# A change to a kernel

A Trainium2 kernel in Tile for eight cores. Each change is traced through the code before it is run; then its result is given, and at the end why.

## The inputs

From the reference program:

~~~python
kernel_name = 'mk_flamingo_gated_d2_seqx_r8_4fc3f5'
~~~

The reference program's inputs, by name, type and shape, before any split over the cores:

~~~text
x: bfloat16 [16, 128, 128]
ctx_1024: bfloat16 [16, 120, 128]
g_xattn: bfloat16 [2]
g_ffn: bfloat16 [2]
L0_xattn_Wq: bfloat16 [128, 128]
L0_xattn_bq: bfloat16 [128]
L0_xattn_Wk: bfloat16 [128, 128]
L0_xattn_bk: bfloat16 [128]
L0_xattn_Wv: bfloat16 [128, 128]
L0_xattn_bv: bfloat16 [128]
L0_xattn_Wo: bfloat16 [128, 128]
L0_xattn_bo: bfloat16 [128]
L0_ffn_norm_scale: bfloat16 [128]
L0_ffn_wg: bfloat16 [128, 16]
L0_ffn_bg: bfloat16 [16]
L0_ffn_w1: bfloat16 [16, 128, 256]
L0_ffn_b1: bfloat16 [16, 256]
L0_ffn_w2: bfloat16 [16, 128, 128]
L0_ffn_b2: bfloat16 [16, 128]
L1_xattn_Wq: bfloat16 [128, 128]
L1_xattn_bq: bfloat16 [128]
L1_xattn_Wk: bfloat16 [128, 128]
L1_xattn_bk: bfloat16 [128]
L1_xattn_Wv: bfloat16 [128, 128]
L1_xattn_bv: bfloat16 [128]
L1_ffn_W_exp: bfloat16 [128, 512]
L1_ffn_b_exp: bfloat16 [512]
L1_ffn_up_weights: bfloat16 [9, 256, 2, 2]
L1_ffn_up_bias: bfloat16 [512]
L1_ffn_down_weights: bfloat16 [9, 256, 2, 2]
L1_ffn_W_con: bfloat16 [512, 128]
L1_ffn_b_con: bfloat16 [128]
L1_ffn_down_bias: bfloat16 [128]
~~~

## The kernel

This version passes the check below. Parts that the changes do not touch are left out, as marked.

~~~python
import math
import numpy as np
import ml_dtypes
import concourse.bass as bass
from concourse import mybir
ACTF = mybir.ActivationFunctionType
ALU = mybir.AluOpType
AX = mybir.AxisListType
F32 = mybir.dt.float32
BF16 = mybir.dt.bfloat16
CORES = ("core_a", "core_b", "hbm")
S, M, D, E = 128, 120, 128, 16
EPS = 1e-5
BIG = 3.0e38
def input_shard_spec():
    return {"x": (CORES, None, None), "ctx_1024": (CORES, None, None)}
C_ID = 0
C_MASK = 128
C_EROW = 132
C_N = 136
# ... lines 21 to 41 left out
def kernel(tc, ins, outs):
# ... lines 43 to 52 left out
    ):
        def prep(shape=(128, 512), dt=F32, tag="prep"):
            return ps.tile(list(shape), dt, name=tag, bufs=2 if tag in ("big0", "big1") else 1)
        def small(b, shape=(128, 512), dt=F32):
            return ps.tile(list(shape), dt, name=f"small{b}", bufs=1)
        def big(b, shape=(128, 512)):
            return ps.tile(list(shape), F32, name=f"big{b}", bufs=2)
        def sb(b, shape, dt, name, bufs=1):
            return a.tile(list(shape), dt, name=f"{name}_{b}", bufs=bufs)
        def tile(name, shape, dt=BF16):
            return w.tile(list(shape), dt, name=name)
        def load(t, src, eng=nc.sync):
            eng.dma_start(out=t, in_=src)
        row = lambda n: ins[n].rearrange("(r d) -> r d", d=128)
        colv = lambda n: ins[n].rearrange("(r p) -> p r", p=128)
        x_in = tile("x_in", [128, 2, 128])
        ct = tile("ct", [128, C_N])
        wk, wq, wv, wo = [tile(n, [128, 128]) for n in ("wk", "wq", "wv", "wo")]
        ctx = tile("ctx", [128, 2, 128])
        cols = tile("cols", [128, 14])
        brow = tile("brow", [1, 3, 128])
        gat = tile("gat", [128, 4])
# ... lines 75 to 79 left out
        zs = tile("zs", [64, 28, 128])
        ut = tile("ut", [64, 16 * 127])
        dt_ = tile("dt_", [64, 16 * 127])
        uv = tile("uv", [128, 2, 2, 4])
        dv = tile("dv", [128, 2, 2, 4])
        wexp = tile("wexp", [128, 512])
        wcon = tile("wcon", [128, 4, 128])
        wq1, wk1, wv1 = [tile(n, [128, 128]) for n in ("wq1", "wk1", "wv1")]
        brow2 = tile("brow2", [2, 128])
        upw = ins["L1_ffn_up_weights"].rearrange("k q a b -> k (q a b)")
        dnw = ins["L1_ffn_down_weights"].rearrange("k q a b -> k (q a b)")
        uoff = [16 * (2 ** k - 1) for k in range(7)]
        doff = [sum(2 ** (10 - q) for q in range(k)) for k in range(7)]
        w1d = ins["L0_ffn_w1"].rearrange("e h d -> h e d")
        ones = tile("ones", [128, 128])
        nc.vector.memset(ones[:], 1.0)
        hot = tile("hot", [128, 512])
        nc.gpsimd.memset(hot[:], 1.0)
        def heat(n, cols=256):
            heater = prep((128, 512), F32, "spare")
            for _ in range(n):
                nc.tensor.matmul(heater[:, 0:cols], hot[:, 0:128], hot[:, 0:cols], start=True, stop=True)
        load(x_in[:], ins["x"].rearrange("b s d -> s b d"))
        load(ct[:], cst[:, :])
        load(wk[:], ins["L0_xattn_Wk"][:, :])
        load(ctx[:M], ins["ctx_1024"].rearrange("b s d -> s b d"))
        load(wq[:], ins["L0_xattn_Wq"][:, :])
        load(cols[:, 1:2], colv("L0_xattn_bk"))
# ... lines 108 to 156 stand in the diff
            load(brow2[0:1], row("L1_ffn_b_con"))
            load(brow2[1:2], row("L1_ffn_down_bias"))
        mhalf = tile("mhalf", [128, 2], F32)
        nc.vector.memset(mhalf[:], -0.5)
        epsv = tile("epsv", [128, 2], F32)
        nc.vector.memset(epsv[:, 0:1], EPS)
        nc.vector.memset(epsv[:, 1:2], EPS * EPS / (1.0 + EPS))
        warm = tile("warm", [128, 4], F32)
        nc.scalar.activation(warm[:, 0:1], mhalf[:, 0:1], ACTF.Exp)
        negm = [tile(f"negm{b}", [128, 4, 32]) for b in range(2)]
        lpad = [tile(f"lpad{b}", [128, 20], F32) for b in range(2)]
        vaug = [tile(f"vaug{b}", [128, E, 9]) for b in range(2)]
        for b in range(2):
# ... lines 170 to 175 stand in the diff
            st = sb(b, [128, 6], F32, "st" + tag)
            mv = sb(b, [128, 2], F32, "mv" + tag)
            v = sb(b, [128, n], F32, "v" + tag)
            nc.vector.bn_stats(st[:], xt)
            nc.vector.bn_aggr(mv[:], st[:])
            nc.vector.tensor_tensor(v[:], mv[:, 1:2].broadcast_to([128, n]), epsv[:, 0:n], ALU.add)
            return mv, v
        def rpow(b, v, tag, n=1):
            r = sb(b, [128, n], F32, "r" + tag)
            nc.gpsimd.tensor_tensor(r[:], v[:], mhalf[:, 0:n], ALU.pow)
            return r
        def center(b, xt, mv, r, tag):
            xn = sb(b, [128, 128], BF16, "xn" + tag)
            nc.vector.tensor_scalar(xn[:], xt, mv[:, 0:1], r, op0=ALU.subtract, op1=ALU.mult)
            return xn
        def tsmall(b, t):
            p = small(b, (128, 128), BF16)
            transpose(p[:], t[:])
            return p
        x1, base, x2, x3 = [None] * 2, [None] * 2, [None] * 2, [None] * 2
        wT = tile("wT", [128, 4, 128])
        vec = tile("vec", [128, 3], F32)
        ctxT = tile("ctxT", [128, 2, M])
        kbd = [tile(f"kbd{b}", [128, 4, M]) for b in range(2)]
        tg = tile("tg", [128, 4], F32)
        mask = ct[:, C_MASK:C_MASK + 4].unsqueeze(2).broadcast_to([128, 4, M])
        mv, v, r1, xn1, xnT, qT = [None] * 2, [None] * 2, [None] * 2, [None] * 2, [None] * 2, [None] * 2
        for b in range(2):
            mv[b], v[b] = ln_stats(b, x_in[:, b], "1")
            r1[b] = rpow(b, v[b], "1")
        heat(6, 512)
        pw = prep((128, 128), BF16)
        transpose(pw[:], wk[:])
        nc.vector.tensor_copy(wT[:, 0], pw[:])
        for b in range(2):
            xn1[b] = center(b, x_in[:, b], mv[b], r1[b][:], "1")
        pc = prep((128, 2, 128), BF16, "big1")
        for b in range(2):
            nc.tensor.transpose(pc[:, b, 0:M], ctx[:M, b], ct[:M, C_ID:C_ID + M])
        nc.scalar.copy(ctxT[:], pc[:, :, 0:M])
        p = tsmall(0, xn1[0])
        xnT[0] = sb(0, [128, 128], BF16, "xnT")
        nc.scalar.copy(xnT[0][:], p[:])
        pw = prep((128, 128), BF16)
        transpose(pw[:], wq[:])
        nc.scalar.copy(wT[:, 1], pw[:])
        pk = prep((128, 2, M), F32, "big1")
        nc.tensor.matmul(pk[:], wT[:, 0], ctxT[:], start=True, stop=True)
        p = tsmall(1, xn1[1])
        xnT[1] = sb(1, [128, 128], BF16, "xnT")
        nc.scalar.copy(xnT[1][:], p[:])
        nc.vector.tensor_copy(vec[:, 0:2], cols[:, 0:2])
        nc.vector.scalar_tensor_tensor(kbd[0][:], pk[:, 0].unsqueeze(1).broadcast_to([128, 4, M]), vec[:, 1:2], mask,
# ... lines 229 to 237 stand in the diff
            return pq
        def query(b, pq):
            qT[b] = sb(b, [128, 128], BF16, "qT")
            nc.vector.tensor_scalar(qT[b][:], pq[:], vec[:, 0:1], 8.0 ** -0.5, op0=ALU.add, op1=ALU.mult)
        def max_mm(b, j, tag):
            rr = slice(32 * j, 32 * j + 32)
            s1 = prep((128, 4, M), F32, tag)
            nc.tensor.matmul(s1[:].rearrange("p i k -> p (i k)"), qT[b][rr], kbd[b][rr].rearrange("p i k -> p (i k)"),
                             start=True, stop=True)
            return s1
        def max_red(b, j, s1):
            nc.vector.tensor_reduce(negm[b][:, j, 0:4], s1[:], axis=AX.X, op=ALU.max, negate=True)
        nT, pT = [None] * 2, [None] * 2
        def max_t(b, eng):
            pn = tsmall(b, negm[b][:].rearrange("p j c -> p (j c)").unsqueeze(1)[:, 0])
            nT[b] = sb(b, [128, 128], BF16, "nT")
            (nc.scalar.copy if eng else nc.vector.tensor_copy)(nT[b][:], pn[:])
            pT[b] = sb(b, [128, 4, 4, 128], BF16, "pT")
        def prob_mm(b, js, tags):
            s2 = [prep((128, 512), F32, t) for t in tags]
            for i in range(4):
                for j, s in zip(js, s2):
                    rr = slice(32 * j, 32 * j + 32)
                    o = s[:M, i * 128:i * 128 + 128]
                    nc.tensor.matmul(o, kbd[b][rr, i], qT[b][rr], start=True, stop=False)
                    nc.tensor.matmul(o, ct[rr, C_EROW + i:C_EROW + i + 1].broadcast_to([32, M]), nT[b][rr],
                                     start=False, stop=True)
            return s2
        def prob_exp(b, j, s):
            nc.scalar.activation(pT[b][:M, j].rearrange("p i q -> p (i q)"), s[:M], ACTF.Exp)
        po = [None] * 2
        def pv_mm(b, hs):
            if hs[0] == 0:
                po[b] = small(b, (128, E, 9))
            for h in hs:
                nc.tensor.matmul(po[b][:, h], pT[b][:M, h // 4, h % 4], vaug[b][:M, h], start=True, stop=True)
        obs = [None] * 2
        def attn_o(b):
            rec = sb(b, [128, E], F32, "rec")
            nc.vector.reciprocal(rec[:], po[b][:, :, 8])
            ob = obs[b] = sb(b, [128, E, 8], BF16, "ob")
            nc.vector.tensor_tensor(ob[:], po[b][:, :, 0:8], rec[:].unsqueeze(2).broadcast_to([128, E, 8]), ALU.mult)
        def attn_w(b):
            pot = small(b, (128, 128), BF16)
            transpose(pot[:], obs[b][:].rearrange("p h d -> p (h d)"))
            oT = sb(b, [128, 128], BF16, "oT")
            nc.vector.tensor_copy(oT[:], pot[:])
            px = small(b, (128, 128))
            nc.tensor.matmul(px[:], oT[:], wT[:, 3], start=True, stop=True)
            return px
# ... lines 288 to 347 stand in the diff
        dgu = tile("dgu", [128, 4, 4, 128])
        dgd = tile("dgd", [128, 4, 4, 128])
        def diag_u(j, eng):
            eng.tensor_tensor(dgu[:, j], ident4,
                              cu[:, j // 2, j % 2].rearrange("p a b -> p (a b)").unsqueeze(2).broadcast_to([128, 4, 128]),
                              ALU.mult)
        def diag_d(i, eng):
# ... lines 355 to 372 stand in the diff
                src = ut[0:nn, uoff[k]:uoff[k] + 16 * lo].rearrange("n (j r w c) -> n c j w r", j=4, w=2, c=2)
# ... lines 374 to 392 stand in the diff
            v2 = sb(b, [128, 2], F32, "v2")
            r2[b] = sb(b, [128, 2], F32, "r2")
            nc.vector.bn_stats(st[:], x1[b][:])
            nc.vector.bn_aggr(mv2[b][:], st[:])
            nc.vector.tensor_tensor(v2[:], mv2[b][:, 1:2].broadcast_to([128, 2]), epsv[:], ALU.add)
            nc.gpsimd.tensor_tensor(r2[b][:, 1:2], v2[:, 1:2], mhalf[:, 0:1], ALU.pow)
            return v2
        def ln2_p(b, v2):
            nc.gpsimd.tensor_tensor(r2[b][:, 0:1], v2[:, 0:1], mhalf[:, 0:1], ALU.pow)
        def ln2_b(b):
            xn = center(b, x1[b][:], mv2[b], r2[b][:, 1:2], "2")
            return tsmall(b, xn)
        def ln2_c(b, p, eng):
            if eng:
                nc.scalar.activation(xn2T[b][:], p[:], ACTF.Copy, scale=vec[:, 2:3])
# ... lines 408 to 424 stand in the diff
            th[b] = sb(b, [128, 16], F32, "th")
            nc.scalar.activation(th[b][:], lpad[b][:, 0:16], ACTF.Tanh, bias=nmx[b][:], scale=0.5)
        def router_c(b, pg):
            nc.vector.tensor_copy(gT[b][:], pg[:])
            gscr = nc.dram_tensor(f"gscr{b}", [16, 128], BF16)
            nc.sync.dma_start(out=gscr[:, :], in_=gT[b][:])
            nc.sync.dma_start(out=gbc[b][:], in_=gscr[:, :].rearrange("(a e) t -> a e t", a=1).broadcast_to([128, 16, 128]))
        def ffn_base_a(b):
            xf = sb(b, [128, 128], F32, "xf")
            nc.gpsimd.tensor_scalar(xf[:], x1[b][:], mv2[b][:, 0:1], r2[b][:, 0:1], op0=ALU.subtract, op1=ALU.mult)
            return xf
        def ffn_base_b(b, xf):
            base[b] = tile(f"base{b}", [128, 128], F32)
            nc.vector.scalar_tensor_tensor(base[b][:], xf[:], tg[:, 2:3], x1[b][:], op0=ALU.mult, op1=ALU.add)
        py, vs = [None] * 2, [[None] * 4 for _ in range(2)]
        hs, sas, ubs = {}, {}, {}
        cycle = ["big0", "big1", "prep", "big0", "big1", "spare"]
        turn = [0]
        def bank(shape=(128, 512), dt=F32):
# ... lines 444 to 456 stand in the diff
                                 start=False, stop=(ei == 3))
        def h_all(b, q):
            h_bias(b, q)
            for c in range(2):
                h_mm(b, q, c)
        def silu(b, q):
            sas[b, q] = sb(b, [128, 512], BF16, "sa", 2)
            nc.scalar.activation(sas[b, q][:], hs[b, q][0][:], ACTF.Silu, scale=1.702)
        def lin(b, q):
            ubs[b, q] = sb(b, [128, 512], BF16, "ub", 2)
            nc.scalar.copy(ubs[b, q][:], hs[b, q][1][:])
        def glu(b, q):
            sc = sb(b, [128, 512], BF16, "sc", 2)
            nc.vector.tensor_scalar(sc[:], sas[b, q][:], kclamp, 1.0 / 1.702, op0=ALU.min, op1=ALU.mult)
            u = sb(b, [128, 512], BF16, "u", 2)
            nc.vector.tensor_scalar(u[:], ubs[b, q][:], -6.0, 8.0, op0=ALU.max, op1=ALU.min)
            vs[b][q] = sb(b, [128, 512], BF16, "v", 4)
            nc.vector.tensor_tensor(vs[b][q][:], sc[:], u[:], ALU.mult)
        def moe_y0(b):
            py[b] = small(b, (128, 128))
            nc.tensor.matmul(py[b][:], gT[b][:], b2[:], start=True, stop=False)
        ss = {}
        def moe_s(b, q, eng=nc.vector):
            ss[b, q] = sb(b, [128, 512], BF16, "s", 4)
            eng.tensor_tensor(ss[b, q][:], vs[b][q][:], gbc[b][:, 4 * q:4 * q + 4].rearrange("p e t -> p (e t)"), ALU.mult)
        def moe_y(b, q, last=False):
            for ei in range(4):
# ... lines 484 to 490 stand in the diff
            for k in ks:
                lo = 2 ** k
                t = tile(f"g{k}", [128, 4, 2, lo])
                g = fus[:, 0:8].rearrange("p (j l) -> p j l", j=4) if k == 1 else gcur[0]
                nc.gpsimd.tensor_tensor(
                    t[:], fus[:, fuo[k]:fuo[k] + 8 * lo].rearrange("p (j w l) -> p j w l", j=4, w=2),
                    g.unsqueeze(2).broadcast_to([128, 4, 2, lo]), ALU.mult)
                gcur[0] = t[:].rearrange("p j w l -> p j (w l)")
        def router_b1(b):
            dn = sb(b, [128, 16], F32, "dn")
            nc.vector.tensor_scalar(dn[:], th[b][:], -1.0, 1.0, op0=ALU.mult, op1=ALU.add)
            nu = sb(b, [128, 16], F32, "nu")
            nc.vector.scalar_tensor_tensor(nu[:], th[b][:], 1.0, sel[b][:], op0=ALU.add, op1=ALU.mult)
# ... lines 504 to 507 left out
            nc.vector.scalar_tensor_tensor(gs[:], nu[:], 1.0, rd[:], op0=ALU.mult, op1=ALU.mult, accum_out=sm[:])
# ... lines 509 to 511 left out
            nc.vector.tensor_scalar(gb[:], gs[:], rs[:], None, op0=ALU.mult)
            return gb
        def router_b2(b, gb):
# ... lines 515 to 600 stand in the diff
            nc.scalar.copy(v1[:M], pv1[:M])
        fds = tile("fds", [128, 1016])
        fdo = [sum(2 ** (9 - q) for q in range(k)) for k in range(7)]
        def sel_down():
            fd = [bank((128, 512)), bank((128, 504))]
            for k in range(7):
# ... lines 607 to 609 left out
                for rw in range(2):
                    nc.tensor.matmul(dst.rearrange("p (n c) -> p n c", c=2), zs[0:r, 14 + 2 * k + rw], src[:, rw],
                                     start=(rw == 0), stop=(rw == 1))
            nc.scalar.copy(fds[:, 0:512], fd[0][:])
            nc.scalar.copy(fds[:, 512:1016], fd[1][:])
        hcur = [fds[:, fdo[6]:fdo[6] + 8]]
        def path_down():
            for k in range(5, -1, -1):
                nn = 2 ** (8 - k)
                t = tile(f"h{k}", [128, nn, 2])
                nc.gpsimd.tensor_tensor(
                    t[:], fds[:, fdo[k]:fdo[k] + 2 * nn].rearrange("p (n c) -> p n c", c=2),
                    hcur[0].unsqueeze(2).broadcast_to([128, nn, 2]), ALU.mult)
                hcur[0] = t[:].rearrange("p n c -> p (n c)")
        def coef_down():
            d7 = dv[:, 0].rearrange("p n (w c) -> p w n c", w=2)
            d8 = dv[:, 1].rearrange("p n (w c) -> p w n c", w=2)
            for i1 in range(2):
                nc.gpsimd.tensor_tensor(cd[:, i1], d7, d8[:, i1].unsqueeze(3).broadcast_to([128, 2, 2, 2]), ALU.mult)
# ... lines 629 to 635 left out
        def fold_up_t():
            pe = bank((128, 4, 128), BF16)
            for j in range(4):
                transpose(pe[:, j], wexp[:, j * 128:j * 128 + 128])
            nc.scalar.copy(wexpT[:], pe[:])
        def fold_up_a():
            pp_ = bank((128, 4, 128))
            pgb = bank((128, 4))
            for j in range(4):
                nc.tensor.matmul(pp_[:, j], gcur[0][:, j], wexpT[:, j], start=True, stop=True)
                nc.tensor.matmul(pgb[:, j:j + 1], gcur[0][:, j], cols[:, 9 + j:10 + j], start=True, stop=True)
            nc.scalar.copy(PT[:], pp_[:])
            nc.scalar.copy(gb_[:], pgb[:])
        def fold_up_b():
            pwu = bank()
            for j in range(4):
                nc.tensor.matmul(pwu[:], PT[:, j], dgu[:, j].rearrange("p i o -> p (i o)"), start=(j == 0), stop=(j == 3))
            nc.scalar.copy(wup[:].rearrange("p j o -> p (j o)"), pwu[:])
        def fold_up_c():
            tb = tile("tb", [128, 4, 4], F32)
            nc.gpsimd.tensor_tensor(tb[:], cu[:].rearrange("p a b c d -> p (c d) (a b)"),
                                    gb_[:].unsqueeze(1).broadcast_to([128, 4, 4]), ALU.mult)
            t1 = tile("tb1", [128, 4, 2], F32)
            nc.gpsimd.tensor_tensor(t1[:], tb[:, :, 0:2], tb[:, :, 2:4], ALU.add)
            t2 = tile("tb2", [128, 4], F32)
            nc.gpsimd.tensor_tensor(t2[:], t1[:, :, 0], t1[:, :, 1], ALU.add)
            nc.gpsimd.tensor_tensor(ubias[:], t2[:], cols[:, 5:9], ALU.add)
        def fold_down_a():
            pwc = bank((128, 4, 128))
            for j in range(4):
                for i in range(4):
                    nc.tensor.matmul(pwc[:, j], dgd[:, i, j], wcon[:, i], start=(i == 0), stop=(i == 3))
            nc.scalar.copy(wc[:], pwc[:])
        def fold_down_b():
            pwd = bank((128, 4, 128))
            h = hcur[0].rearrange("p (j i) -> p j i", j=4)
# ... lines 672 to 735 stand in the diff
            prT = sb(b, [128, 128], BF16, "prT")
            nc.vector.tensor_copy(prT[:M], pp[:M])
            rs = sb(b, [128, 1], F32, "rs1")
# ... lines 739 to 745 stand in the diff
            x3[b] = tile(f"x3_{b}", [128, 128], F32)
            nc.vector.scalar_tensor_tensor(x3[b][:], pos[:], rg[:], x2[b][:], op0=ALU.mult, op1=ALU.add)
            mv_, v_ = ln_stats(b, x3[b][:], "4")
            st4[b] = mv_, rpow(b, v_, "4")
        every = [tile(f"every{b}", [128, 8, 128]) for b in B2]
        mine = [tile(f"mine{b}", [128, 128]) for b in B2]
        ubT = tile("ubT", [128, 128])
        nc.gpsimd.memset(ubT[:], 0.0)
# ... lines 754 to 764 stand in the diff
            p = tsmall(b, center(b, x3[b][:], st4[b][0], st4[b][1][:], "4"))
            xT = sb(b, [128, 128], BF16, "xT4")
            nc.vector.tensor_copy(xT[:], p[:])
            return xT
        def ffn_up(b, xT):
            for i in range(4):
                nc.tensor.matmul(ph[b][:, i * 128:i * 128 + 128], wup[:, i], xT[:], start=False, stop=(i == 3))
            gl[b] = sb(b, [128, 4, 128], BF16, "gl")
            nc.scalar.activation(gl[b][:].rearrange("p i t -> p (i t)"), ph[b][:], ACTF.Gelu)
        def ffn_down(b):
            pf = small(b, (128, 128))
            nc.tensor.matmul(pf[:], ones[0:2, 0:128], brow2[:], start=True, stop=False)
# ... lines 777 to 797 stand in the diff
        xT1 = ffn_t(1)
        ffn_up(1, xT1)
        ffn_down(0)
        ffn_down(1)
        od = out.rearrange("(r t) (u v) d -> t r u (v d)", t=2, v=8)
        with tc.collective(replica_groups=[list(range(8))], shared_outs=[every[0][:], every[1][:]], sems=2) as cc:
            incs = []
            for b in B2:
                incs.append(cc.remote_dma_broadcast_einops(every[b][:], mine[b][:], remote_sem=cc.sems[b],
# ... lines 807 to 811 left out
~~~

## The check

Each version is built for the chip and then run in the instruction-level simulator with its race detector on. The run must end, and the outputs must be finite and agree with the reference within bounds. A version can fail by a data race, a semaphore race, a deadlock, NaN or inf, wrong values, a read of memory that it has not written, or a refusal by the build. The simulator fills memory that was never written with NaN and refuses most reads of bytes that still belong to an earlier tile. Tile gives a tile its slot at its first write; tiles of one tag take their slots in the order in which the code first writes them, while other ready work may be reordered; a deadlock over slots is found when the kernel is built.

## Change 1, to the kernel above

~~~diff
--- before.py
+++ after.py
@@ -108,49 +108,52 @@
         load(cols[:, 0:1], colv("L0_xattn_bq"))
         load(wv[:], ins["L0_xattn_Wv"][:, :])
         load(wo[:], ins["L0_xattn_Wo"][:, :])
+        load(wk1[:], ins["L1_xattn_Wk"][:, :])
+        load(wq1[:], ins["L1_xattn_Wq"][:, :])
+        load(cols[:, 4:5], colv("L1_xattn_bk"))
+        load(cols[:, 3:4], colv("L1_xattn_bq"))
         load(gat[:, 0:2], ins["g_xattn"].rearrange("(a e) -> a e", a=1).broadcast_to([128, 2]))
         load(gat[:, 2:4], ins["g_ffn"].rearrange("(a e) -> a e", a=1).broadcast_to([128, 2]))
         load(cols[:, 13:14], colv("L0_xattn_bv"))
         load(brow[:, 1], row("L0_xattn_bo"))
+        load(wv1[:], ins["L1_xattn_Wv"][:, :])
+        load(brow[:, 2], row("L1_xattn_bv"))
         for t in range(2):
             load(uv[:, t], upw[7 + t].rearrange("(n o f) -> o n f", n=2, f=4))
         zsd = csel[:, :].rearrange("p (z q) -> p z q", q=128)
         load(zs[:, 0:14], zsd[:, 0:14])
-        for k in range(7):
+        def up_load(k, eng):
             f = 4 * 2 ** k
             nn = 2 ** (6 - k)
             load(ut[0:nn, uoff[k]:uoff[k] + 4 * f].rearrange("n (j f) -> n j f", j=4),
-                 upw[k].rearrange("(j n f) -> n j f", j=4, f=f))
+                 upw[k].rearrange("(j n f) -> n j f", j=4, f=f), eng)
+        for k in range(3):
+            up_load(k, nc.sync)
         load(cols[:, 2:3], colv("L0_ffn_norm_scale"))
-        b1z = tile("b1z", [128, 256])
+        b1z = tile("b1z", [64, 256])
         nc.vector.memset(b1z[:], 0.0)
-        load(b1z[0:16], ins["L0_ffn_b1"][:, :])
+        for c in range(2):
+            load(b1z[32 * c:32 * c + 16], ins["L0_ffn_b1"][:, :])
         load(wg[:], ins["L0_ffn_wg"][:, :])
         load(bg[:], ins["L0_ffn_bg"].rearrange("(a e) -> a e", a=1).broadcast_to([128, 16]))
         load(w1[:, 0:4], w1d[:, 0:4])
         load(w1[:, 4:10], w1d[:, 4:10])
         load(w1[:, 10:16], w1d[:, 10:16])
+        for t in range(2):
+            load(dv[:, t], dnw[7 + t].rearrange("(n o f) -> o n f", n=2, f=4))
         load(b2[:], ins["L0_ffn_b2"][:, :])
-        load(zs[:, 14:28], zsd[:, 14:28])
         load(w2[:], ins["L0_ffn_w2"].rearrange("e h d -> h e d"))
-        load(wk1[:], ins["L1_xattn_Wk"][:, :])
-        load(wq1[:], ins["L1_xattn_Wq"][:, :])
-        load(wv1[:], ins["L1_xattn_Wv"][:, :])
         def down_load(k, eng):
             r = 2 ** k
             nn = 2 ** (8 - k)
             load(dt_[0:r, doff[k]:doff[k] + 4 * nn].rearrange("r (n f) -> r n f", n=nn),
                  dnw[k].rearrange("(n r f) -> r n f", n=nn, f=4), eng)
-        down_load(5, nc.sync)
-        down_load(6, nc.sync)
         load(wexp[:], ins["L1_ffn_W_exp"][:, :])
-        load(cols[:, 3:4], colv("L1_xattn_bq"))
-        load(cols[:, 4:5], colv("L1_xattn_bk"))
-        load(brow[:, 2], row("L1_xattn_bv"))
+        load(zs[:, 14:28], zsd[:, 14:28])
+        for k in range(1, 7):
+            down_load(k, nc.sync)
         def late_loads():
             load(cols[:, 9:13], colv("L1_ffn_b_exp"))
-            for t in range(2):
-                load(dv[:, t], dnw[7 + t].rearrange("(n o f) -> o n f", n=2, f=4))
             load(wcon[:], ins["L1_ffn_W_con"].rearrange("(j o) d -> o j d", j=4))
         def last_loads():
             load(cols[:, 5:9], colv("L1_ffn_up_bias"))
@@ -170,6 +173,8 @@
             nc.gpsimd.memset(negm[b][:], 0.0)
             nc.gpsimd.memset(vaug[b][:], 1.0)
             nc.gpsimd.memset(lpad[b][:], BIG)
+        for k in (6, 5, 4):
+            up_load(k, nc.gpsimd)
         def transpose(outp, in_, k=128):
             nc.tensor.transpose(outp, in_, ct[:k, C_ID:C_ID + k])
         def ln_stats(b, xt, tag, n=1):
@@ -229,9 +234,8 @@
                                        op0=ALU.add, op1=ALU.mult)
         kT1 = tile("kT1", [128, M])
         nc.scalar.activation(kT1[:], pk[:, 1], ACTF.Identity, bias=vec[:, 1:2])
+        up_load(3, nc.gpsimd)
         nc.gpsimd.tensor_tensor(kbd[1][:], kT1[:].unsqueeze(1).broadcast_to([128, 4, M]), mask, ALU.mult)
-        for k in range(2):
-            down_load(k, nc.gpsimd)
         def query_mm(b):
             pq = small(b, (128, 128))
             nc.tensor.matmul(pq[:], wT[:, 1], xnT[b][:], start=True, stop=True)
@@ -288,60 +292,6 @@
         def attn_x(b, px):
             x1[b] = tile(f"x1_{b}", [128, 128], F32)
             nc.vector.scalar_tensor_tensor(x1[b][:], px[:], tg[:, 0:1], xr[:, b], op0=ALU.mult, op1=ALU.add)
-        pq0 = query_mm(0)
-        pq1 = query_mm(1)
-        query(0, pq0)
-        heat(1)
-        s = {}
-        s[0, 0] = max_mm(0, 0, "big0")
-        s[0, 1] = max_mm(0, 1, "big0")
-        max_red(0, 0, s[0, 0])
-        query(1, pq1)
-        max_red(0, 1, s[0, 1])
-        pw = prep((128, 2, 128), BF16)
-        transpose(pw[:, 0], wv[:])
-        transpose(pw[:, 1], wo[:])
-        nc.scalar.copy(wT[:, 2:4], pw[:])
-        nc.scalar.activation(tg[:], gat[:], ACTF.Tanh)
-        heat(1, 512)
-        s[0, 2] = max_mm(0, 2, "big0")
-        pv = prep((128, 2, 128), F32)
-        for b in range(2):
-            nc.tensor.matmul(pv[:M, b], ctxT[:, b], wT[:, 2], start=True, stop=True)
-            nc.scalar.copy(vaug[b][:M, :, 0:8], pv[:M, b].rearrange("p (h d) -> p h d", d=8))
-        max_red(0, 2, s[0, 2])
-        heat(1, 512)
-        s[0, 3] = max_mm(0, 3, "big0")
-        max_red(0, 3, s[0, 3])
-        s[1, 0] = max_mm(1, 0, "big1")
-        s[1, 1] = max_mm(1, 1, "big1")
-        pb = prep((128, 128))
-        nc.tensor.matmul(pb[:], cols[:, 13:14].broadcast_to([128, 128]), wT[:, 3], start=True, stop=False)
-        nc.tensor.matmul(pb[:], ones[0:1, 0:128], brow[:, 1], start=False, stop=True)
-        tgo = tile("tgo", [128, 128], F32)
-        nc.scalar.activation(tgo[:], pb[:], ACTF.Copy, scale=tg[:, 0:1])
-        xr = tile("xr", [128, 2, 128], F32)
-        for b in range(2):
-            nc.gpsimd.tensor_tensor(xr[:, b], tgo[:], x_in[:, b], ALU.add)
-        for k in range(2, 5):
-            down_load(k, nc.gpsimd)
-        heat(1, 512)
-        max_t(0, 1)
-        max_red(1, 0, s[1, 0])
-        s[1, 2] = max_mm(1, 2, "big1")
-        max_red(1, 1, s[1, 1])
-        e0 = prob_mm(0, range(4), ("big0", "big0", "spare", "prep"))
-        s[1, 3] = max_mm(1, 3, "big1")
-        max_red(1, 2, s[1, 2])
-        max_red(1, 3, s[1, 3])
-        for j in range(4):
-            prob_exp(0, j, e0[j])
-        max_t(1, 0)
-        e1 = prob_mm(1, range(2), ("big1", "big1"))
-        pv_mm(0, range(0, 16))
-        e1 += prob_mm(1, (2, 3), ("big0", "big0"))
-        for j in range(4):
-            prob_exp(1, j, e1[j])
         ident4 = ct[:, C_ID:C_ID + 128].unsqueeze(1).broadcast_to([128, 4, 128])
         cu = tile("cu", [128, 2, 2, 2, 2])
         cd = tile("cd", [128, 2, 2, 2, 2])
@@ -355,18 +305,20 @@
             eng.tensor_tensor(dgd[:, i], ident4,
                               cd[:, i // 2, i % 2].rearrange("p a b -> p (a b)").unsqueeze(2).broadcast_to([128, 4, 128]),
                               ALU.mult)
-        for j1 in range(2):
-            for j0 in range(2):
-                nc.gpsimd.tensor_tensor(
-                    cu[:, j1, j0],
-                    uv[:, 1].rearrange("p i0 (i1 c) -> p c i1 i0", c=2)[:, j1],
-                    uv[:, 0].rearrange("p n (i0 c) -> p n c i0", c=2)[:, j1, j0].unsqueeze(1).broadcast_to([128, 2, 2]),
-                    ALU.mult)
-        diag_u(0, nc.gpsimd)
-        fu = [prep((128, 504), F32, "prep"), prep((128, 512), F32, "spare")]
+        def coef_up():
+            for j1 in range(2):
+                for j0 in range(2):
+                    nc.gpsimd.tensor_tensor(
+                        cu[:, j1, j0],
+                        uv[:, 1].rearrange("p i0 (i1 c) -> p c i1 i0", c=2)[:, j1],
+                        uv[:, 0].rearrange("p n (i0 c) -> p n c i0", c=2)[:, j1, j0].unsqueeze(1).broadcast_to([128, 2, 2]),
+                        ALU.mult)
+        fu = [None, None]
         fuo = [8 * (2 ** k - 1) for k in range(7)]
         fus = tile("fus", [128, 1016])
         def sel_up(ks):
+            if ks[0] == 0:
+                fu[0], fu[1] = prep((128, 504), F32, "big0"), prep((128, 512), F32, "big0")
             for k in ks:
                 nn, lo = 2 ** (6 - k), 2 ** k
                 dst = fu[1][:, 0:512] if k == 6 else fu[0][:, fuo[k]:fuo[k] + 8 * lo]
@@ -374,19 +326,14 @@
                 for c in range(2):
                     nc.tensor.matmul(dst.rearrange("p (j w r) -> p j w r", j=4, w=2), zs[0:nn, 2 * k + c], src[:, c],
                                      start=(c == 0), stop=(c == 1))
-        attn_o(0)
-        sel_up(range(4))
-        px0 = attn_w(0)
-        sel_up((4,))
-        attn_x(0, px0)
-        sel_up((5, 6))
-        nc.scalar.copy(fus[:, 0:504], fu[0][:])
-        nc.scalar.copy(fus[:, 504:1016], fu[1][:])
         xn2T = [tile(f"xn2T{b}", [128, 128]) for b in range(2)]
         gT = [tile(f"gT{b}", [16, 128]) for b in range(2)]
         gbc = [tile(f"gbc{b}", [128, E, 128]) for b in range(2)]
         mv2, r2 = [None] * 2, [None] * 2
-        nc.vector.tensor_scalar(vec[:, 2:3], cols[:, 2:3], (1.0 + EPS) ** -0.5, None, op0=ALU.mult)
+        def moe_const():
+            nc.vector.tensor_scalar(vec[:, 2:3], cols[:, 2:3], (1.0 + EPS) ** -0.5, None, op0=ALU.mult)
+            b1o = b1z[32:48, 1:256:2]
+            nc.vector.tensor_scalar(b1o, b1o, 1.0, None, op0=ALU.add)
         def ln2_a(b):
             st = sb(b, [128, 6], F32, "st2")
             mv2[b] = sb(b, [128, 2], F32, "mv2")
@@ -408,17 +355,22 @@
             else:
                 nc.vector.tensor_scalar(xn2T[b][:], p[:], vec[:, 2:3], None, op0=ALU.mult)
         nmx, sel, th = [None] * 2, [None] * 2, [None] * 2
-        def router_a(b):
+        def router_l(b):
             pl = small(b, (128, 16))
             nc.tensor.matmul(pl[:], xn2T[b][:], wg[:], start=True, stop=True)
+            return pl
+        mx = [None] * 2
+        def router_a(b, pl):
             lp = lpad[b]
             nc.vector.tensor_tensor(lp[:, 0:16], pl[:], bg[:], ALU.add)
-            mx = sb(b, [128, 8], F32, "mx")
-            nc.vector.max(mx[:], lp[:])
+            mx[b] = sb(b, [128, 8], F32, "mx")
+            nc.vector.max(mx[b][:], lp[:])
             nmx[b] = sb(b, [128, 1], F32, "nmx")
-            nc.vector.tensor_scalar(nmx[b][:], mx[:, 4:5], -0.5, None, op0=ALU.mult)
+            nc.vector.tensor_scalar(nmx[b][:], mx[b][:, 4:5], -0.5, None, op0=ALU.mult)
+        def router_s(b):
+            lp = lpad[b]
             rep = sb(b, [128, 20], F32, "rep")
-            nc.vector.match_replace(rep[:], mx[:], lp[:], -BIG)
+            nc.vector.match_replace(rep[:], mx[b][:], lp[:], -BIG)
             sel[b] = sb(b, [128, 16], F32, "sel")
             nc.vector.tensor_tensor(sel[b][:], rep[:, 0:16], lp[:, 0:16], ALU.not_equal)
         def router_t(b):
@@ -444,13 +396,12 @@
             turn[0] += 1
             return prep(shape, dt, cycle[(turn[0] - 1) % 6])
         def h_bias(b, q):
-            hs[b, q] = []
-            for c in range(2):
-                h = bank()
-                nc.tensor.matmul(h[:], b1z[:, c:256:2],
-                                 ct[:, C_ID + 4 * q:C_ID + 4 * q + 4].unsqueeze(2).broadcast_to([128, 4, 128]),
+            hs[b, q] = [bank(), bank()]
+            for c, h in enumerate(hs[b, q]):
+                o = C_ID + 32 * c + 4 * q
+                nc.tensor.matmul(h[:], b1z[32 * c:32 * c + 32, c:256:2],
+                                 ct[32 * c:32 * c + 32, o:o + 4].unsqueeze(2).broadcast_to([32, 4, 128]),
                                  start=True, stop=False)
-                hs[b, q].append(h)
         def h_mm(b, q, c):
             for ei in range(4):
                 nc.tensor.matmul(hs[b, q][c][:, ei * 128:ei * 128 + 128], w1[:, 4 * q + ei, c:256:2], xn2T[b][:],
@@ -484,7 +435,7 @@
                 nc.tensor.matmul(py[b][:], ss[b, q][:, ei * 128:ei * 128 + 128], w2[:, 4 * q + ei],
                                  start=False, stop=(last and ei == 3))
         def moe_x(b):
-            x2[b] = tile(f"x2_{b}", [128, 128], F32)
+            x2[b] = tile(f"x2_{b}", [128, 128])
             nc.vector.scalar_tensor_tensor(x2[b][:], py[b][:], tg[:, 2:3], base[b][:], op0=ALU.mult, op1=ALU.add)
         gcur = [None]
         def path_up(ks):
@@ -515,86 +466,42 @@
             pg = small(b, (16, 128), BF16)
             transpose(pg[:], gb[:])
             return pg
-        v20 = ln2_a(0)
-        b1o = b1z[0:16, 1:256:2]
-        nc.vector.tensor_scalar(b1o, b1o, 1.0, None, op0=ALU.add)
-        ln2_p(0, v20)
-        xf0 = ffn_base_a(0)
-        path_up(range(1, 5))
-        nc.scalar.activation(warm[:, 1:2], mhalf[:, 0:1], ACTF.Silu)
-        pv_mm(1, range(16))
-        attn_o(1)
-        h_bias(0, 0)
-        p = ln2_b(0)
-        px1 = attn_w(1)
-        ln2_c(0, p, 0)
-        attn_x(1, px1)
-        v21 = ln2_a(1)
-        for c in range(2):
-            h_mm(0, 0, c)
-        router_a(0)
-        silu(0, 0)
-        router_t(0)
-        lin(0, 0)
-        h_all(0, 1)
-        p = ln2_b(1)
-        gb0 = router_b1(0)
-        ln2_c(1, p, 1)
-        silu(0, 1)
-        lin(0, 1)
-        pg0 = router_b2(0, gb0)
-        router_c(0, pg0)
-        router_a(1)
-        h_all(1, 0)
-        router_t(1)
-        silu(1, 0)
-        lin(1, 0)
-        ln2_p(1, v21)
-        xf1 = ffn_base_a(1)
-        path_up((5, 6))
-        glu(0, 0)
-        gb1 = router_b1(1)
-        h_all(0, 2)
-        silu(0, 2)
-        lin(0, 2)
-        pg1 = router_b2(1, gb1)
-        router_c(1, pg1)
-        glu(0, 1)
-        late_loads()
-        ffn_base_b(0, xf0)
-        for j in range(1, 4):
-            diag_u(j, nc.gpsimd)
         def h_group(b, q):
             h_all(b, q)
             silu(b, q)
             lin(b, q)
         k1 = tile("k1", [128, 2, M])
-        cq = tile("cq", [1, 2, M])
+        cq = tile("cq", [128, 2, M], F32)
+        wqc = tile("wqc", [128, 128])
+        wqm = tile("wqm", [128, 1], F32)
+        wqj = tile("wqj", [128, 128])
         v1 = tile("v1", [128, 2, 128])
         AT = tile("AT", [128, 128])
         kq = tile("kq", [128, 1], F32)
         kqb = tile("kqb", [128, 1])
         wv1T = tile("wv1T", [128, 128])
         def l1_kv_a():
-            pa = bank((128, 128))
-            nc.tensor.matmul(pa[:], wk1[:], wq1[:], start=True, stop=True)
+            nc.scalar.activation(wqj[:], wq1[:], ACTF.Copy, scale=-1.0 / 128, accum_out=wqm[:])
+            nc.scalar.activation(wqc[:], wq1[:], ACTF.Identity, bias=wqm[:])
+            pa = prep((128, 128))
+            nc.tensor.matmul(pa[:], wk1[:], wqc[:], start=True, stop=True)
             nc.scalar.copy(AT[:], pa[:])
-            pb = bank((128, 4))
-            nc.tensor.matmul(pb[:, 0:1], wq1[:], cols[:, 4:5], start=True, stop=True)
+            pb = prep((128, 4), F32, "spare")
+            nc.tensor.matmul(pb[:, 0:1], wqc[:], cols[:, 4:5], start=True, stop=True)
             nc.tensor.matmul(pb[:, 1:2], wk1[:], cols[:, 3:4], start=True, stop=True)
             nc.scalar.copy(kq[:], pb[:, 0:1])
             nc.scalar.copy(kqb[:], pb[:, 1:2])
-            pvt = bank((128, 128), BF16)
+            pvt = prep((128, 128), BF16)
             transpose(pvt[:], wv1[:])
             nc.scalar.copy(wv1T[:], pvt[:])
         def l1_kv_b():
-            pk1 = bank((128, 2, M))
+            pk1 = prep((128, 2, M), F32, "spare")
             nc.tensor.matmul(pk1[:], AT[:], ctxT[:], start=True, stop=True)
             nc.scalar.activation(k1[:], pk1[:], ACTF.Identity, bias=kq[:])
-            pcq = bank((1, 2, M))
-            nc.tensor.matmul(pcq[:], kqb[:], ctxT[:], start=True, stop=True)
+            pcq = prep((128, 2, M))
+            nc.tensor.matmul(pcq[:], kqb[:].broadcast_to([128, 128]), ctxT[:], start=True, stop=True)
             nc.scalar.copy(cq[:], pcq[:])
-            pv1 = bank((128, 2, 128))
+            pv1 = prep((128, 2, 128), F32, "spare")
             for b in range(2):
                 nc.tensor.matmul(pv1[:M, b], ones[0:1, 0:M], brow[:, 2], start=True, stop=False)
                 nc.tensor.matmul(pv1[:M, b], ctxT[:, b], wv1T[:], start=False, stop=True)
@@ -672,64 +579,27 @@
             for j in range(4):
                 nc.tensor.matmul(pwd[:, j], h[:, j], wc[:, j], start=True, stop=True)
             nc.scalar.copy(wdn[:], pwd[:])
-        glu(1, 0)
-        h_group(1, 1)
-        glu(0, 2)
-        sel_down()
-        path_down()
-        coef_down()
-        for i in range(3):
-            diag_d(i, nc.gpsimd)
-        h_group(0, 3)
-        ffn_base_b(1, xf1)
-        glu(1, 1)
-        l1_kv_a()
-        h_group(1, 2)
-        glu(0, 3)
-        fold_up_t()
-        h_group(1, 3)
-        nc.scalar.activation(warm[:, 2:3], mhalf[:, 0:1], ACTF.Exp)
-        moe_y0(0)
-        moe_s(0, 0)
-        moe_s(0, 1)
-        glu(1, 2)
-        moe_y(0, 0)
-        moe_y(0, 1)
-        moe_s(0, 2)
-        moe_s(0, 3)
-        l1_kv_b()
-        moe_y(0, 2)
-        moe_y(0, 3, True)
-        glu(1, 3)
-        moe_x(0)
-        fold_up_a()
         B2 = range(2)
         st3 = [None] * 2
-        mv_, v_ = ln_stats(0, x2[0][:], "3")
-        st3[0] = mv_, rpow(0, v_, "3")
-        diag_d(3, nc.gpsimd)
-        last_loads()
-        moe_y0(1)
-        for q in range(4):
-            moe_s(1, q)
-            moe_y(1, q, q == 3)
-        fold_up_b()
-        fold_down_a()
         psc, pr, ssum = [None] * 2, [None] * 2, [None] * 2
         st4 = [None] * 2
         def l1_scores(b):
-            psc[b] = prep((128, M), F32, f"big{b}")
-            nc.tensor.matmul(psc[b][:], ones[0:1, 0:128], cq[:, b], start=True, stop=False)
-            p = tsmall(b, center(b, x2[b][:], st3[b][0], st3[b][1][:], "3"))
+            p = tsmall(b, x2[b])
             xT = sb(b, [128, 128], BF16, "xT3")
             nc.vector.tensor_copy(xT[:], p[:])
-            nc.tensor.matmul(psc[b][:], xT[:], k1[:, b], start=False, stop=True)
+            psc[b] = small(b, (128, M))
+            nc.tensor.matmul(psc[b][:], xT[:], k1[:, b], start=True, stop=True)
+        def l1_stats(b):
+            _, v_ = ln_stats(b, x2[b][:], "3")
+            st3[b] = rpow(b, v_, "3")
         def l1_probs(b):
+            sc = sb(b, [128, M], F32, "scr")
+            nc.vector.scalar_tensor_tensor(sc[:], psc[b][:], st3[b][:], cq[:, b], op0=ALU.mult, op1=ALU.add)
             nm = sb(b, [128, 1], F32, "nm")
-            nc.vector.tensor_reduce(nm[:], psc[b][:], axis=AX.X, op=ALU.max, negate=True)
+            nc.vector.tensor_reduce(nm[:], sc[:], axis=AX.X, op=ALU.max, negate=True)
             pr[b] = sb(b, [128, M], BF16, "pr")
             ssum[b] = sb(b, [128, 1], F32, "ssum")
-            nc.scalar.activation(pr[b][:], psc[b][:], ACTF.Exp, bias=nm[:], accum_out=ssum[b][:])
+            nc.scalar.activation(pr[b][:], sc[:], ACTF.Exp, bias=nm[:], accum_out=ssum[b][:])
         def l1_out(b):
             pp = small(b, (128, 128), BF16)
             transpose(pp[:M], pr[b][:])
@@ -739,7 +609,7 @@
             nc.vector.reciprocal(rs[:], ssum[b][:])
             rg = sb(b, [128, 1], F32, "rg")
             nc.vector.tensor_scalar(rg[:], rs[:], tg[:, 1:2], None, op0=ALU.mult)
-            pos = prep((128, 128), F32, f"big{b}")
+            pos = small(b, (128, 128))
             nc.tensor.matmul(pos[:], prT[:M], v1[:M, b], start=True, stop=True)
             return pos, rg
         def l1_x(b, pos, rg):
@@ -754,11 +624,11 @@
         ph, gl = [None] * 2, [None] * 2
         def ffn_bias():
             fold_up_c()
-            pu = prep((4, 128), BF16, "prep")
+            pu = bank((4, 128), BF16)
             transpose(pu[:], ubias[:])
             nc.scalar.copy(ubT[0:4], pu[:])
-        def ffn_up0(b, tag):
-            ph[b] = prep((128, 512), F32, tag)
+        def ffn_up0(b):
+            ph[b] = bank()
             nc.tensor.matmul(ph[b][:], ubT[:], ct[:, C_ID:C_ID + 4].unsqueeze(2).broadcast_to([128, 4, 128]),
                              start=True, stop=False)
         def ffn_t(b):
@@ -777,21 +647,164 @@
             for i in range(4):
                 nc.tensor.matmul(pf[:], gl[b][:, i], wdn[:, i], start=False, stop=(i == 3))
             nc.vector.scalar_tensor_tensor(mine[b][:], pf[:], tg[:, 3:4], x3[b][:], op0=ALU.mult, op1=ALU.add)
+        pq0 = query_mm(0)
+        pq1 = query_mm(1)
+        query(0, pq0)
+        query(1, pq1)
+        s = {}
+        for j, t in enumerate(("big0", "big0", "big1", "big1")):
+            s[0, j] = max_mm(0, j, t)
+        max_red(0, 0, s[0, 0])
+        max_red(0, 1, s[0, 1])
+        pw = prep((128, 2, 128), BF16)
+        transpose(pw[:, 0], wv[:])
+        transpose(pw[:, 1], wo[:])
+        nc.scalar.copy(wT[:, 2:4], pw[:])
+        heat(1, 512)
+        s[1, 0] = max_mm(1, 0, "big0")
+        pv = prep((128, 2, 128), F32)
+        for b in range(2):
+            nc.tensor.matmul(pv[:M, b], ctxT[:, b], wT[:, 2], start=True, stop=True)
+        for b in range(2):
+            nc.scalar.copy(vaug[b][:M, :, 0:8], pv[:M, b].rearrange("p (h d) -> p h d", d=8))
+        max_red(0, 2, s[0, 2])
+        s[1, 1] = max_mm(1, 1, "big0")
+        nc.scalar.activation(tg[:], gat[:], ACTF.Tanh)
+        pb = prep((128, 128), F32, "spare")
+        nc.tensor.matmul(pb[:], cols[:, 13:14].broadcast_to([128, 128]), wT[:, 3], start=True, stop=False)
+        nc.tensor.matmul(pb[:], ones[0:1, 0:128], brow[:, 1], start=False, stop=True)
+        max_red(0, 3, s[0, 3])
+        tgo = tile("tgo", [128, 128], F32)
+        xr = tile("xr", [128, 2, 128], F32)
+        s[1, 2] = max_mm(1, 2, "big1")
+        nc.scalar.activation(tgo[:], pb[:], ACTF.Copy, scale=tg[:, 0:1])
+        for b in range(2):
+            nc.gpsimd.tensor_tensor(xr[:, b], tgo[:], x_in[:, b], ALU.add)
+        l1_kv_a()
+        max_red(1, 0, s[1, 0])
+        max_t(0, 1)
+        s[1, 3] = max_mm(1, 3, "big1")
+        e0 = prob_mm(0, (0, 1), ("spare", "prep"))
+        max_red(1, 1, s[1, 1])
+        e0 += prob_mm(0, (2, 3), ("big0", "big0"))
+        for j in range(4):
+            prob_exp(0, j, e0[j])
+        max_red(1, 2, s[1, 2])
+        max_red(1, 3, s[1, 3])
+        max_t(1, 0)
+        pv_mm(0, range(0, 8))
+        e1 = prob_mm(1, range(4), ("big1", "big1", "spare", "prep"))
+        pv_mm(0, range(8, 16))
+        for j in range(4):
+            prob_exp(1, j, e1[j])
+        l1_kv_b()
+        nc.scalar.activation(warm[:, 1:2], mhalf[:, 0:1], ACTF.Silu)
+        coef_up()
+        for j in range(3):
+            diag_u(j, nc.gpsimd)
+        attn_o(0)
+        sel_up((0, 1, 2))
+        px0 = attn_w(0)
+        sel_up((3, 4))
+        pv_mm(1, range(16))
+        moe_const()
+        attn_x(0, px0)
+        v20 = ln2_a(0)
+        attn_o(1)
+        sel_up((5,))
+        px1 = attn_w(1)
+        sel_up((6,))
+        nc.scalar.copy(fus[:, 0:504], fu[0][:])
+        nc.scalar.copy(fus[:, 504:1016], fu[1][:])
+        turn[0] = 1
+        h_bias(0, 0)
+        p = ln2_b(0)
+        attn_x(1, px1)
+        ln2_c(0, p, 0)
+        v21 = ln2_a(1)
+        pl0 = router_l(0)
+        for c in range(2):
+            h_mm(0, 0, c)
+        router_a(0, pl0)
+        silu(0, 0)
+        router_s(0)
+        router_t(0)
+        lin(0, 0)
+        h_all(0, 1)
+        p = ln2_b(1)
+        gb0 = router_b1(0)
+        ln2_c(1, p, 1)
+        silu(0, 1)
+        lin(0, 1)
+        pl1 = router_l(1)
+        h_all(0, 2)
+        pg0 = router_b2(0, gb0)
+        router_c(0, pg0)
+        router_a(1, pl1)
+        router_t(1)
+        router_s(1)
+        silu(0, 2)
+        lin(0, 2)
+        gb1 = router_b1(1)
+        ln2_p(0, v20)
+        xf0 = ffn_base_a(0)
+        ln2_p(1, v21)
+        xf1 = ffn_base_a(1)
+        path_up(range(1, 7))
+        pg1 = router_b2(1, gb1)
+        router_c(1, pg1)
+        late_loads()
+        glu(0, 0)
+        h_group(0, 3)
+        glu(0, 1)
+        h_group(1, 0)
+        glu(0, 2)
+        h_group(1, 1)
+        glu(0, 3)
+        h_group(1, 2)
+        glu(1, 0)
+        h_group(1, 3)
+        last_loads()
+        nc.scalar.activation(warm[:, 2:3], mhalf[:, 0:1], ACTF.Exp)
+        ffn_base_b(0, xf0)
+        ffn_base_b(1, xf1)
+        glu(1, 1)
+        diag_u(3, nc.gpsimd)
+        coef_down()
+        for i in range(4):
+            diag_d(i, nc.gpsimd)
+        moe_y0(0)
+        for q in range(4):
+            moe_s(0, q)
+            moe_y(0, q, q == 3)
+        glu(1, 2)
+        moe_x(0)
+        glu(1, 3)
+        l1_stats(0)
         l1_scores(0)
+        moe_y0(1)
+        for q in range(4):
+            moe_s(1, q)
+            moe_y(1, q, q == 3)
+        l1_probs(0)
         moe_x(1)
-        mv_, v_ = ln_stats(1, x2[1][:], "3")
-        st3[1] = mv_, rpow(1, v_, "3")
-        l1_probs(0)
-        ffn_bias()
+        l1_stats(1)
         l1_scores(1)
+        fold_up_t()
+        fold_up_a()
         o0 = l1_out(0)
         l1_probs(1)
+        sel_down()
+        path_down()
+        fold_up_b()
+        fold_down_a()
+        l1_x(0, *o0)
+        o1 = l1_out(1)
+        nc.scalar.activation(warm[:, 3:4], mhalf[:, 0:1], ACTF.Gelu)
         fold_down_b()
-        l1_x(0, *o0)
-        nc.scalar.activation(warm[:, 3:4], mhalf[:, 0:1], ACTF.Gelu)
-        ffn_up0(0, "prep")
-        ffn_up0(1, "spare")
-        o1 = l1_out(1)
+        ffn_bias()
+        ffn_up0(0)
+        ffn_up0(1)
         xT0 = ffn_t(0)
         l1_x(1, *o1)
         ffn_up(0, xT0)
~~~

### Trace

1. The diff, in order.
- Loads: the L1 Wk/Wq/Wv loads and their biases move earlier; `up_load` replaces the inline loop, with k=0..2 on sync; `b1z` becomes [64,256] with two loads; `dv` moves earlier; the down loads become `for k in range(1, 7)` on sync.
- After the memsets: `up_load` 6, 5, 4 on gpsimd. After `kT1`: `up_load(3)`; two gpsimd `down_load` calls go.
- Attention schedule: removed here and re-added at the end, including the loss of `for k in range(2, 5): down_load(k, nc.gpsimd)`.
- `coef_up` and `moe_const` become functions; `fu` takes tag big0 twice.
- The router is split into `router_l`, `router_a`, `router_s`.
- `h_bias` uses K=32 row tiles. `x2` becomes bf16.
- L1: `cq` becomes [128,2,M] F32; `wqc`, `wqm`, `wqj` are new; scores and `pos` move to the small tags; `ffn_up0` uses `bank()`.
- The whole schedule is rewritten at the end.

2. Up loads. Is every k covered? `range(3)` gives 0,1,2; `(6, 5, 4)`; then 3. All seven regions of `ut` are written before `sel_up`, and Tile tracks these writes. Complete.

3. Down loads, counted the same way. Before: `down_load(5)`, `down_load(6)`, `range(2)` giving 0,1, and `range(2, 5)` giving 2,3,4; together 0..6. After: the printed calls are only `range(1, 7)`, giving 1..6. Which bytes does k=0 own? With r=1, nn=256, doff[0]=0 the destination is `dt_[0:1, 0:1024]`. For k=1, doff[1]=1024, so the write is `dt_[0:2, 1024:1536]`. For k=2, doff[2]=1536, 256 columns on 4 rows. For k=6, doff[6]=1024+512+256+128+64+32=2016, 16 columns, ending at 2032. No other k touches columns 0..1023.

4. Could another line load k=0? `late_loads` now holds cols 9:13 and wcon. `last_loads` holds cols 5:9 and the two brow2 rows. The omitted lines 75 to 79 precede both the declaration of `dt_` and the def of `down_load`. The old version already loaded k=0 through `range(2)`, and that removal is printed. No memset of `dt_` is printed either.

5. Does anything read k=0? `sel_down` still has `for k in range(7)` and the matmul `zs[0:r, 14 + 2 * k + rw], src[:, rw]`. The definitions of r, dst and src are left out (lines 607 to 609). The only tile that `down_load` fills is `dt_`, and its level-k slices have the r rows that the matmul contracts over, with `src[:, rw]` the counterpart of `src[:, c]` taken from `ut` in `sel_up`. At k=0, r=1: a K=1 matmul moves 512 elements per rw out of row 0, columns 0..1023. That result is `fds[:, 0:512]`, since fdo[0]=0 and fdo[1]=512. `path_down` ends at k=0 with nn=256 and reads `fds[:, 0:512]`, so level 0 is not dead. The new schedule calls `sel_down()` after `l1_probs(1)`. The bytes read there were never written.

6. `h_bias`: for c=1 the weights are `b1z[32:64, 1:256:2]` and the moving operand is ct rows 32..63 at columns C_ID+32+4q. Identity row 32+4q+ei selects b1 row 4q+ei. q=3 reaches column 47, within the loaded 16 rows. The two row tiles write separate `bank()` tiles, which answers a row-tile collision. The +1 is applied only to `b1z[32:48]`, odd columns, the half that c=1 reads.

7. L1 algebra: `wqj` accumulates -1/128 times each row of wq1 into F32 `wqm`, and `wqc` adds it, so each row has zero mean along the input dim. Then x2·A·ctx already drops the mean of x2; `sc = psc*st3 + cq` supplies the inverse deviation. `kqb` broadcast as the stationary operand gives the same `cq` on 128 rows. The terms match. `k1` carries `kq` from `wqc`, so the key bias is centred as well.

8. Slots for `fu`: `fu[0]` is first written at k=0, and `fu[1]` at k=6, both on big0 (two slots). Earlier holders are e0[2] and e0[3], freed by `prob_exp(0, 2)` and `prob_exp(0, 3)`. `turn[0] = 1` makes `h(0,0)` take big1 and prep, `h(0,1)` big0 and big1, `h(0,2)` spare and big0. The first big0 user after `fu` waits on the ACT copy of `fus`, issued earlier. No cycle.

9. "sa" and "ub" have two buffers. `silu(0, 2)` needs `glu(0, 0)` on Vector. Before that, Vector needs only th[1] from `router_t(1)`, issued on ACT before `silu(0, 2)`, and pg1, whose PE transpose follows `h_all(0, 2)`, which has free banks. The chain ends.

10. Small tags: `pl1` is read by `router_a(1)` before `pg1` takes small1. `py[0]` is read by `moe_x(0)` before `l1_scores(0)` needs small0; `psc[0]` is read by `l1_probs(0)` before `l1_out(0)` transposes into small0. Each holder is released by an earlier-issued Vector op.

11. Weighing: the level-0 gap is certain on every schedule, because no producer exists; semaphores cannot supply one. The simulator fills such bytes with NaN, but the cause and first event is the read of unwritten `dt_` by `sel_down`. The other places traced hold. The forecast is a read of never-written memory, with its appearance as a NaN the nearest alternative.

Verdict before the run: it reads memory that it has not written, or goes out of bounds (chance of passing: 4 in 100).

### Result

The version read memory that it had not written, or went out of bounds.

~~~text
concourse.bass_interp.WorkerFailure: Worker process crashed during simulation: 1 (exit code 1), 2 (exit code 1), 3 (exit code 1), 4 (exit code 1), 5 (exit code 1), 6 (exit code 1), 7 (exit code 1), 8 (exit code 1)
Worker 1 raised RuntimeError: Attempt to read data for sbuf tensor dt__122 (id: 23) accessed memory that's uninitialized
(The other workers' errors are in this exception's `raised`, and on stderr.)
~~~

## Trying a fix

Steps 3 and 5 found this fault. The message names `dt__122`, the tile `dt_`, as uninitialized: `range(1, 7)` leaves out level 0, which `sel_down` likely reads. A repair has to supply that load; the sync loop is its place, well before the reader.

~~~diff
--- before.py
+++ after.py
@@ -151,5 +151,5 @@
         load(wexp[:], ins["L1_ffn_W_exp"][:, :])
         load(zs[:, 14:28], zsd[:, 14:28])
-        for k in range(1, 7):
+        for k in range(7):
             down_load(k, nc.sync)
         def late_loads():
~~~

With `range(7)` all seven levels of `dt_` are written once, and level 0 fills row 0, columns 0 to 1023, apart from every other level. The load takes no new tile and no PSUM slot, and the reader waits for it. What remains is a second fault hidden behind the first: the end of the schedule, from `path_down` on, or the bf16 `x2` and centred `wqc` missing the bounds. The traced algebra holds, so a pass is likely. Chance of passing: 90 in 100.

The patched version passed the check.

The run confirms that adding level 0 to the sync loop clears the refusal and that no second fault shows in the simulator; the patched version was not run on a chip. The patch cures the fault and gives up no part of the change. The words "likely reads" rest on the left-out lines 607 to 609. A single `down_load(0, nc.gpsimd)` after `kT1` would be another place; it was not tried.

## Why change 1 failed

The rule comes from the check: the simulator refuses most reads of SBUF bytes that nothing has written, this one among them, and Tile's ordering cannot supply a missing producer. Before the change, the k=0 call of `for k in range(2): down_load(k, nc.gpsimd)` wrote these bytes.

A chip would be harmed too (not run): level 0 would multiply leftover SBUF bytes in place of `dnw[0]`, and the products would go on through `fds` and `hcur` into `wdn`.

The trace in hindsight. Step 3 decided it by counting the levels loaded before and after, and step 5 tied the gap to `sel_down`; the numbers of both hold when recounted. Step 5 leans on left-out lines for `src` and says so. The message supports it, though it names the tile and not the instruction that read it. The pass of the patched version bears out steps 6 to 10 as far as the check goes; it settles nothing about a chip.

To carry over. When a change regroups loads that were split over several loops and queues, list the indices loaded before and after, and compare them with the indices the consumer's loop still reads.
